# A change to a kernel

A Trainium2 kernel in raw Bass. Each change is traced through the code before it is run; then its result is given, and at the end why.

## The inputs

From the reference program:

~~~python
kernel_name = 'mk_xattn_ffn_d2_seqx_r8_957b13'
~~~

The reference program's inputs, by name, type and shape:

~~~text
x: float32 [4, 256, 256]
ctx_1024: float32 [4, 256, 128]
fside_BxSx2_0: float32 [4, 256, 2]
L0_xattn_Wq: float32 [256, 256]
L0_xattn_Wkv: float32 [128, 512]
L0_xattn_Wout: float32 [256, 256]
L0_xattn_bout: float32 [256]
L0_ffn_router_weight: float32 [16, 256]
L0_ffn_e_bias: float32 [16]
L0_ffn_w_up: float32 [16, 256, 128]
L0_ffn_w_down: float32 [16, 128, 256]
L0_ffn_shared_up: float32 [256, 512]
L0_ffn_shared_down: float32 [512, 256]
L1_xattn_Wq: float32 [256, 256]
L1_xattn_bq: float32 [256]
L1_xattn_Wk: float32 [128, 256]
L1_xattn_bk: float32 [256]
L1_xattn_Wv: float32 [128, 256]
L1_xattn_bv: float32 [256]
L1_xattn_Wkv_dca: float32 [128, 512]
L1_xattn_bkv_dca: float32 [512]
L1_xattn_qn_w: float32 [16]
L1_xattn_qn_b: float32 [16]
L1_xattn_kn_w: float32 [16]
L1_xattn_kn_b: float32 [16]
L1_xattn_kn_dca_w: float32 [16]
L1_xattn_kn_dca_b: float32 [16]
L1_xattn_Wo: float32 [256, 256]
L1_xattn_bo: float32 [256]
L1_ffn_gate_w: float32 [60, 256]
L1_ffn_shared_gate_w: float32 [1, 256]
L1_ffn_w13: float32 [60, 352, 256]
L1_ffn_w2: float32 [60, 256, 176]
L1_ffn_se_gate_up_w: float32 [1408, 256]
L1_ffn_se_down_w: float32 [256, 704]
~~~

## The kernel

This version passes the check below. Parts that the changes do not touch are left out, as marked.

~~~python
from contextlib import ExitStack
import numpy as np
import concourse.bass as bass
from concourse import mybir
from concourse.alu_op_type import AluOpType as ALU
ACT = mybir.ActivationFunctionType
F32 = mybir.dt.float32
BF16 = mybir.dt.bfloat16
U32 = mybir.dt.uint32
AX_X = mybir.AxisListType.X
P = 128
D = 256
KD = D // P
B = 4
S = 256
T = B * S
NT = T // P
QT = S // P
CD = 128
G = 8
# ... lines 21 to 24 left out
MAIN = S - DCA
# ... lines 26 to 47 left out
L0 = Layer("l0", 32, 1, float(1.0 / np.sqrt(np.float32(8))))
# ... lines 49 to 56 left out
class Mem:
    def __init__(self, nc, ctx):
        self.nc, self.ctx = nc, ctx
        self.stage_sems, self.old_sems = [], []
    def sb(self, name, shape, dt=F32, ctx=None):
        return (ctx or self.ctx).enter_context(self.nc.sbuf_tensor(name, shape, dt))
    def sem(self, name, ctx=None):
        s = (ctx or self.ctx).enter_context(self.nc.semaphore(name))
        if ctx is not None:
            self.stage_sems.append(s)
        return s
    def clear_sems(self, dve):
        for s in self.old_sems:
            dve.sem_clear(s)
        self.old_sems = []
def rsqrt_vector(nc, dve, chain, var, eps, work, root_in, root_out, turn=1):
    v, y, r, t = work
    if eps is not None:
# ... lines 75 to 83 left out
        ins = nc.vector.bn_stats(m.bn[:, i, :], m.xs[:, i, :])
    chain.link(ins)
    for i in range(NT):
        ins = nc.vector.bn_aggr(m.mv[:, i, :], m.bn[:, i, :])
# ... lines 88 to 95 left out
def transpose_tile(nc, m, bank, src):
    for c in range(KD):
        ins = nc.tensor.transpose(m.ps[:, bank, c * P:(c + 1) * P], src[:, c * P:(c + 1) * P], m.ident[:])
    return ins
def transposed_copy_biased(nc, m, i, bank, dst, bias):
    for c in range(KD):
        ins = nc.scalar.activation(dst[:, c, i * P:(i + 1) * P], m.ps[:, bank, c * P:(c + 1) * P], ACT.Identity,
                                   bias=bias[:, c:c + 1])
    return ins
def transposed_copy(nc, m, i, bank, dst):
    return nc.scalar.copy(dst[:, :, i * P:(i + 1) * P],
                          m.ps[:, bank, 0:D].rearrange("p (c t) -> p c t", c=KD))
def matmul_tile(nc, out, xT, i, w, bias=None, ones=None):
    for c in range(KD):
        ins = nc.tensor.matmul(out, xT[:, c, i * P:(i + 1) * P], w[:, c, :], start=(c == 0),
                               stop=(c == KD - 1 and bias is None))
    if bias is not None:
        ins = nc.tensor.matmul(out, ones, bias, start=False, stop=True)
# ... lines 114 to 127 left out
        ins = nc.tensor.transpose(m.ps[:, SPLIT_BANKS[s % SB], j * P:(j + 1) * P],
                                  tile[:, 4 * th + j, half * P:(half + 1) * P], m.ident[:])
    return ins
def split_writes(sp, m, stacks, s, part_dma):
    src, half, th = SPLITS[s]
    for part, rows in enumerate(Q_ROWS if src == "q" else K_ROWS):
        dst = stacks[src][half * P:(half + 1) * P, rows, th * SW:(th + 1) * SW]
        sp.dma_start(dst, bcast(m.part[:, s % SB, part, :], 1, dst.shape[1])
                     ).then_inc(part_dma[s % SB], 16)
def prep_l0(nc, m, io):
    lay = L0
# ... lines 139 to 157 left out
        ps = m.ps
# ... lines 159 to 243 left out
            act.wait_ge(ang_ready, 1)
            nc.scalar.activation(trig[:], ang[:], ACT.Sin).then_inc(trig_ready, 1)
            layernorm_scalar(nc, act, m, root_in, root_out)
            act.wait_ge(ones_set, 1)
            for i in range(NT):
                act.wait_ge(kv_ps, i + 1)
                nc.scalar.copy(m.v0[:, i, :, 0:lay.hd],
                               ps[:, 2 + i % 2, 0:D].rearrange("p (h e) -> p h e", h=32)).then_inc(v_copied, 1)
            for i in range(NT):
                if i == 3:
                    split_scalar(nc, act, m, K_SPLITS, split_ps, part_dma, hi_ready, rest_ready, mid_ready)
                act.wait_ge(xt_ps, i + 1)
                transposed_copy(nc, m, i, 2 + i % 2, m.xT).then_inc(xt_ready, 1)
            split_scalar(nc, act, m, Q_SPLITS, split_ps, part_dma, hi_ready, rest_ready, mid_ready)
        @block.gpsimd
        def _(pool):
            nc.gpsimd.memset(m.v1[:], 0.0)
            pool.wait_ge(ld_const, 32)
            nc.gpsimd.tensor_copy(m.ident_bf[:], m.ident[:])
            for n in range(2 * NT):
                if n == NT:
                    split_gpsimd(nc, pool, m, K_SPLITS, mid_ready, rest_ready, part_dma, lo_ready)
                i = n % NT
                dst = (m.k_tm if n < NT else m.q_tm)[:, i, :].rearrange("p (a e) -> p a e", e=2)
                sin = rot[:, n % 2, 0, :].rearrange("p (a e) -> p a e", e=2)
                cos = rot[:, n % 2, 1, :].rearrange("p (a e) -> p a e", e=2)
                pool.wait_ge(rot_ready, n + 1)
                nc.gpsimd.tensor_tensor(dst[:, :, 1], sin[:, :, 0], cos[:, :, 1], ALU.add).then_inc(rot_done, 1)
            split_gpsimd(nc, pool, m, Q_SPLITS, mid_ready, rest_ready, part_dma, lo_ready)
def split_scalar(nc, act, m, splits, split_ps, part_dma, hi_ready, rest_ready, mid_ready):
    def high(s):
        act.wait_ge(split_ps, s + 1)
        if s >= SB:
            act.wait_ge(part_dma[s % SB], 16 * WRITES * (s // SB))
        nc.scalar.copy(m.part[:, s % SB, 0, :], m.ps[:, SPLIT_BANKS[s % SB], :]).then_inc(hi_ready, 1)
    high(splits[0])
    for s in splits:
        if s + 1 in splits:
            high(s + 1)
        act.wait_ge(rest_ready, s + 1)
        nc.scalar.copy(m.part[:, s % SB, 1, :], m.rest[:, s % SB, :]).then_inc(mid_ready, 1)
def split_vector(nc, dve, m, splits, hi_ready, lo_ready, rest_ready):
    for s in splits:
        dve.wait_ge(hi_ready, s + 1)
        if s >= SB:
            dve.wait_ge(lo_ready, s - SB + 1)
        nc.vector.tensor_tensor(m.rest[:, s % SB, :], m.ps[:, SPLIT_BANKS[s % SB], :], m.part[:, s % SB, 0, :],
                                ALU.subtract).then_inc(rest_ready, 1)
def split_gpsimd(nc, pool, m, splits, mid_ready, rest_ready, part_dma, lo_ready):
    for s in splits:
        pool.wait_ge(rest_ready, s + 1)
        pool.wait_ge(mid_ready, s + 1)
        if s >= SB:
            pool.wait_ge(part_dma[s % SB], 16 * WRITES * (s // SB))
        nc.gpsimd.tensor_tensor(m.part[:, s % SB, 2, :], m.rest[:, s % SB, :], m.part[:, s % SB, 1, :],
                                ALU.subtract).then_inc(lo_ready, 1)
UNIT_BUFS = {"l0": 6, "l1": 4}
AHEAD = 2
PROBS = 4
LAG = 1
TURN_LAG = 2
def attention(nc, m, lay, io):
    U, GR, R, SH, W, hd = lay.units, lay.groups, lay.rows, lay.shifts, lay.vw, lay.hd
    cuts = ((0, S),) if SH == 1 else ((0, MAIN), (MAIN, S))
    v = m.v0 if lay is L0 else m.v1
    ps = m.ps
    CT = 4 // SH
    HG = 2 * CT
    NG = G // HG
# ... lines 313 to 318 stand in the diff
    with ExitStack() as ctx:
        def sem(n):
            return m.sem(lay.name + "a_" + n, ctx)
        qs = m.sb(lay.name + "_qs", [tiles[-1] + lay.krows, NBUF, GT, S], BF16, ctx)
        ks = m.sb(lay.name + "_ks", [tiles[-1] + lay.krows, NBUF, GT, S], BF16, ctx)
        prob = m.sb(lay.name + "_prob", [P, PROBS, 2, QT, S], ctx=ctx)
        mx = m.sb(lay.name + "_mx", [P, 2, QT, SH, G], ctx=ctx)
        neg = m.sb(lay.name + "_neg", [P, 2, QT, SH, 2, G], BF16, ctx)
        negT = m.sb(lay.name + "_negT", [2 * SH * G, 2, S], BF16, ctx)
        sumsT = m.sb(lay.name + "_sumsT", [P, 2, 2 * S], ctx=ctx)
        zero_row = m.rest[0:1, 0, 0:2 * S]
        rec = m.sb(lay.name + "_rec", [P, 2, QT, CT * SH], ctx=ctx)
        ctxv = m.sb(lay.name + "_ctxv", [P, 2, QT, CT * SH, hd], ctx=ctx)
        tok = m.rest[:, 1, :].rearrange("p (c q r) -> p c q r", c=2, q=QT)
        loaded = [sem(f"loaded{b}") for b in range(NBUF)]
        shifted = [sem(f"shifted{b}") for b in range(NBUF)]
        ones_ld, zero_row_set = m.ones_ld[lay.name], sem("zero_row_set")
        s_ps, s_max, step, neg_ready = sem("s_ps"), sem("s_max"), sem("step"), sem("neg_ready")
        negT_ps, negT_ready, t_ps, t_exp = sem("negT_ps"), sem("negT_ready"), sem("t_ps"), sem("t_exp")
        weighed, sums_copied, tok_ps, tok_used = sem("weighed"), sem("sums_copied"), sem("tok_ps"), sem("tok_used")
        inverted, weighted = sem("inverted"), sem("weighted")
        block = ctx.enter_context(nc.Block())
        def score_bank(n):
            return n % 3 * 2 if n < AHEAD * UP else 0
        def turn_at(n):
            past = n - TURN_LAG - (CT - 1)
            return past // CT * 2 + past % CT if past >= 0 and past % CT < 2 and past // CT * CT < PAIRS else None
        @block.sync
        def _(sp):
            def load(u, b):
                bt, g = u // GR, u % GR
                if g == 0 and bt % 2 == 0:
                    for a in (bt, bt + 1):
                        sp.wait_ge(m.part_dma[lay.name][a], 16 * WRITES * len(SPLITS) // SB)
                for dst, src in ((qs, "q"), (ks, "k")):
                    for k, row in enumerate(tiles):
                        dims = (g * G + k * GT) * hd
                        stack = m.stacks[lay.name][src][dims:dims + GT * hd, :, bt * S:(bt + 1) * S]
                        sp.dma_start(dst[row:row + R, b, :, :], stack.rearrange("(h d) j t -> (d j) h t", d=hd)
                                     ).then_inc(loaded[b], 16)
            def shift_rows(u, b):
                sp.wait_ge(negT_ready, u + 1)
                for k, row in enumerate(tiles):
                    for r in range(2 * SH):
                        sp.dma_start(qs[row + R + r:row + R + r + 1, b, :, :],
                                     negT[r * G + k * GT:r * G + (k + 1) * GT, b % 2, :]).then_inc(shifted[b], 16)
            for u in range(NBUF):
                load(u, u)
            for u in range(U):
                shift_rows(u, u % NBUF)
                if u >= AHEAD and u + NBUF - AHEAD < U:
                    n = u - AHEAD
                    sp.wait_ge(t_ps, UP * (n + 1))
                    load(n + NBUF, n % NBUF)
        @block.gpsimd
        def _(pool):
            nc.gpsimd.memset(zero_row, 0.0).then_inc(zero_row_set, 1)
            for b in range(NBUF):
                for row in tiles:
                    pool.dma_start(ks[row + R:row + lay.krows, b, :, :], io[lay.name + "_ones"][:, 0:GT, :]
                                   ).then_inc(ones_ld, 16)
            def normalise(c):
                gi = c // 2
                u = gi // NG
                bt, col = u // GR, (u % GR * G + gi % NG * HG) * hd
                sums = tok[:, c % 2, :, :].rearrange("p q (n r) -> p q n r", n=CT)[:, :, :, 0:W]
                sums = sums.rearrange("p q n (s e) -> p q n s e", s=SH)
                pool.wait_ge(inverted, c + 1)
                for q in range(QT):
                    dst = m.attn[:, bt * QT + q, col:col + HG * hd]
                    weight = bcast(rec[:, c % 2, q, :], 2, hd)
                    if SH == 1:
                        out = dst.rearrange("p (k c n e) -> p k c n e", k=2, c=2, n=2)[:, :, c % 2, :, :]
                        src = sums[:, q, :, 0, 0:hd].rearrange("p (k n) e -> p k n e", k=2)
                        weight = weight.rearrange("p (k n) e -> p k n e", k=2)
                    else:
                        out = ctxv[:, c % 2, q, :, :].rearrange("p (n s) e -> p n s e", s=SH)
                        src = sums[:, q, :, :, 0:hd]
                        weight = weight.rearrange("p (n s) e -> p n s e", s=SH)
                    ins = nc.gpsimd.tensor_tensor(out, src, weight, ALU.mult)
                ins.then_inc(weighted, 1)
                if SH == 2:
                    pool.wait_ge(weighted, c + 1)
                    parts = ctxv[:, c % 2, :, :, :].rearrange("p q (n s) e -> p q n s e", s=SH)
                    dst = m.attn[:, bt * QT:(bt + 1) * QT, col + c % 2 * CT * hd:col + (c % 2 + 1) * CT * hd]
                    nc.gpsimd.tensor_tensor(dst.rearrange("p q (n e) -> p q n e", e=hd),
                                            parts[:, :, :, 0, :], parts[:, :, :, 1, :], ALU.add)
            for n in range(PAIRS + TURN_LAG + 1):
                if turn_at(n) is not None:
                    normalise(turn_at(n))
        @block.tensor
        def _(pe):
            turned = [0]
            maxed = [0]
            def scores(n):
# ... lines 414 to 430 stand in the diff
                    pe.wait_ge(negT_ready, u)
                if turned[0]:
                    pe.wait_ge(tok_used, turned[0])
                out = ps[0:2 * SH * G, 7, 384:512].bitcast(BF16)
                for qt in range(QT):
                    ins = nc.tensor.transpose(out[:, qt * P:(qt + 1) * P],
                                              neg[:, u % 2, qt, :, :, :].rearrange("p s k g -> p (s k g)"),
                                              m.ident_bf[:])
                ins.then_inc(negT_ps, 1)
                maxed[0] += 1
            def shifted_scores(n):
                u, i = n // UP, n % UP
                b = u % NBUF
                if i == 0:
                    pe.wait_ge(shifted[b], 32 * SH * RT * (u // NBUF + 1))
                if n >= 2:
                    pe.wait_ge(t_exp, n - 1)
                for kt in range(QT):
                    for k in range(2):
                        _, row, col = lay.place(i, k)
                        ins = nc.tensor.matmul(ps[:, 2 + 2 * (n % 2) + k, kt * S:(kt + 1) * S],
                                               ks[row:row + lay.krows, b, col, kt * P:(kt + 1) * P],
                                               qs[row:row + lay.krows, b, col, :], start=True, stop=True)
                ins.then_inc(t_ps, 1)
            def values(c):
                pe.wait_ge(t_exp, CT * (c + 1) // 2)
                if c % 2 == 0 and c >= 2:
                    pe.wait_ge(sums_copied, c // 2)
                for kt in range(QT):
                    for j in range(CT):
                        n, k = CT // 2 * c + j % (CT // 2), j // (CT // 2)
                        head = n // UP % GR * G + lay.place(n % UP, k)[0]
                        row = j * P // CT
                        ins = nc.tensor.matmul(ps[row:row + W, 6, (c % 2) * S:(c % 2 + 1) * S],
                                               v[:, n // UP // GR * QT + kt, head, :], prob[:, n % PROBS, k, kt, :],
                                               start=(kt == 0), stop=(kt == QT - 1))
                ins.then_inc(weighed, 1)
            def token_sums(c):
                gi = c // 2
                pe.wait_ge(sums_copied, gi + 1)
                if c >= 1:
                    pe.wait_ge(tok_used, c)
                pe.wait_ge(negT_ready, maxed[0])
                for q in range(QT):
                    ins = nc.tensor.transpose(ps[:, 7, q * P:(q + 1) * P],
                                              sumsT[:, gi % 2, (c % 2) * S + q * P:(c % 2) * S + (q + 1) * P],
                                              m.ident[:])
                ins.then_inc(tok_ps, 1)
                turned[0] += 1
            pe.wait_ge(zero_row_set, 1)
            nc.tensor.matmul(ps[:, 6, :], m.ones_row[:], zero_row, start=True, stop=True)
            for n in range(AHEAD * UP):
                scores(n)
                if n == UP:
                    transposed_maxima(0)
            pe.wait_ge(ones_ld, 16 * RT * NBUF)
            for n in range(PAIRS + TURN_LAG + 1):
                if n + AHEAD * UP < PAIRS:
                    scores(n + AHEAD * UP)
                if n < PAIRS:
                    shifted_scores(n)
                    if n % UP == 0 and n // UP + 1 < U:
                        transposed_maxima(n // UP + 1)
                if n >= LAG and (n - LAG + 1) % (CT // 2) == 0 and n - LAG < PAIRS:
                    values((n - LAG + 1) // (CT // 2) - 1)
                if turn_at(n) is not None:
                    token_sums(turn_at(n))
        @block.vector
        def _(dve):
            m.clear_sems(dve)
            chain = Chain(dve, step)
# ... lines 502 to 507 stand in the diff
                    ins = nc.vector.reduce_max(
                        mx[:, u % 2, :, s, first:second + 1:second - first].rearrange("p q k -> p k q"),
# ... lines 510 to 516 stand in the diff
                                                   -1.0, None, ALU.mult))
                for q in range(QT):
                    ins = nc.vector.scalar_tensor_tensor(neg[:, u % 2, q, :, 1, :], mx[:, u % 2, q, :, :], -1.0,
                                                         neg[:, u % 2, q, :, 0, :], ALU.mult, ALU.subtract)
                ins.then_inc(neg_ready, 1)
            def inverses(c):
                dve.wait_ge(tok_used, c + 1)
                if c >= 2:
                    dve.wait_ge(weighted, c - 1)
                sums = tok[:, c % 2, :, :].rearrange("p q (n r) -> p q n r", n=CT)[:, :, :, 0:W]
                nc.vector.reciprocal(rec[:, c % 2, :, :].rearrange("p q (n s) -> p q n s", s=SH),
                                     sums.rearrange("p q n (s e) -> p q n s e", s=SH)[:, :, :, :, hd]
                                     ).then_inc(inverted, 1)
            for n in range(AHEAD * UP):
                maxima(n)
                if n % UP == UP - 1:
                    negated(n // UP)
            for n in range(PAIRS + TURN_LAG + 1):
                if n + AHEAD * UP < PAIRS:
                    maxima(n + AHEAD * UP)
                    if n % UP == UP - 1:
                        negated(n // UP + AHEAD)
                if turn_at(n) is not None:
                    inverses(turn_at(n))
        @block.scalar
        def _(act):
            def maxima_rows(u):
                act.wait_ge(negT_ps, u + 1)
                if u >= 2:
                    act.wait_ge(shifted[(u - 2) % NBUF], 32 * SH * RT * ((u - 2) // NBUF + 1))
                nc.scalar.copy(negT[:, u % 2, :], ps[0:2 * SH * G, 7, 384:512].bitcast(BF16)
                               ).then_inc(negT_ready, 1)
            def exponentials(n):
                act.wait_ge(t_ps, n + 1)
                if n >= PROBS:
                    act.wait_ge(weighed, 2 * (n - PROBS) // CT + 1)
                nc.scalar.activation(prob[:, n % PROBS, :, :, :].rearrange("p h k q -> p (h k q)"),
                                     ps[:, 2 + 2 * (n % 2):4 + 2 * (n % 2), :].rearrange("p b n -> p (b n)"),
                                     ACT.Exp, scale=lay.scale).then_inc(t_exp, 1)
            def copied_sums(gi):
                act.wait_ge(weighed, 2 * (gi + 1))
                if gi >= 2:
                    act.wait_ge(tok_ps, 2 * (gi - 1))
                nc.scalar.copy(sumsT[:, gi % 2, :], ps[:, 6, :]).then_inc(sums_copied, 1)
            def token_copy(c):
                act.wait_ge(tok_ps, c + 1)
                if c >= 2:
                    act.wait_ge(weighted, c - 1)
                nc.scalar.copy(tok[:, c % 2, :, :].rearrange("p q r -> p (q r)"), ps[:, 7, 0:QT * P]
                               ).then_inc(tok_used, 1)
            maxima_rows(0)
            for n in range(PAIRS + TURN_LAG + 1):
                if n < PAIRS:
                    exponentials(n)
                    if n % UP == 0 and n // UP + 1 < U:
                        maxima_rows(n // UP + 1)
                if n >= CT and n % CT == 0 and n <= PAIRS:
                    copied_sums(n // CT - 1)
                if turn_at(n) is not None:
                    token_copy(turn_at(n))
def attention_output(nc, m, name, w_dram, b_dram, v_bias=None):
    with ExitStack() as ctx:
        def sem(n):
            return m.sem(name + n, ctx)
        w = m.sb(name + "w", [P, KD, D], ctx=ctx)
        b = m.sb(name + "b", [P, D], ctx=ctx)
        ld, bias_ld, bias_added = (sem(n) for n in ("ld", "bias_ld", "bias_added"))
        at_ps, at_ready, out_ps, out_used = (sem(n) for n in ("at_ps", "at_ready", "out_ps", "out_used"))
        block = ctx.enter_context(nc.Block())
        @block.sync
        def _(sp):
            sp.dma_start(w[:], w_dram.rearrange("(c p) n -> p c n", p=P)).then_inc(ld, 16)
            sp.dma_start(b[:], b_dram.partition_broadcast(P)).then_inc(bias_ld, 16)
        @block.tensor
        def _(pe):
            for i in range(NT + 1):
                if i < NT:
                    if i >= 2:
                        pe.wait_ge(at_ready, i - 1)
                    transpose_tile(nc, m, i % 2, m.attn[:, i, :]).then_inc(at_ps, 1)
                if i == 1:
                    pe.wait_ge(ld, 16)
                if i >= 1:
                    t = i - 1
                    pe.wait_ge(at_ready, t + 1)
# ... lines 602 to 605 left out
        def _(act):
            for i in range(NT):
                act.wait_ge(at_ps, i + 1)
                ins = (transposed_copy(nc, m, i, i % 2, m.xT) if v_bias is None else
# ... lines 610 to 620 left out
def rounds(eng, n, body):
# ... lines 622 to 624 left out
    elif n > 3:
# ... lines 626 to 632 left out
GRP, GSZ = 4, 4
def route_l0(nc, m, io):
    with ExitStack() as ctx:
# ... lines 636 to 642 left out
        top, second, t0, gsum = (sb(n, [NT * GRP]) for n in ("top", "second", "t0", "gsum"))
        later = sb("later", [GRP, GRP])
        more, same = sb("more", [NT, GRP, GRP]), sb("same", [NT, GRP, GRP])
# ... lines 646 to 673 left out
        def _(dve):
# ... lines 675 to 685 left out
            v.tensor_tensor(second[:], hi[:, :, 0], hi[:, :, 1], ALU.min)
            link(v.tensor_tensor(t0[:], lo[:, :, 0], lo[:, :, 1], ALU.max))
            link(v.tensor_tensor(gsum[:], second[:], t0[:], ALU.max))
            link(v.tensor_tensor(second[:], gsum[:], top[:], ALU.add))
            gs = second[:].rearrange("p (i g) -> p i g", g=GRP)
# ... lines 691 to 696 left out
            link(v.tensor_reduce(rank[:], same[:], AX_X, ALU.add))
# ... lines 698 to 708 left out
            link(v.tensor_reduce(den[:], biased[:], AX_X, ALU.add))
# ... lines 710 to 720 left out
        ins = matmul_tile(nc, m.ps[:, 2, i * n:(i + 1) * n], m.xT, i, w)
# ... lines 722 to 724 left out
        ins = nc.vector.max(top8[:, i, :], values[:, i, :])
    link(ins)
    for i in range(NT):
        ins = nc.vector.max_index(idx8[:, i, :], top8[:, i, :], values[:, i, :])
# ... lines 729 to 735 left out
def experts_l0(nc, m, io):
    with ExitStack() as ctx:
# ... lines 738 to 748 left out
        def _(sp):
            for g in range(1, NG):
# ... lines 751 to 754 left out
                if g <= PAIRS:
                    load_weights(sp, m, io, 2 * (g - 1))
        @block.tensor
        def _(pe):
            def hidden(n, slot, half, loads, first):
                if half == 0:
                    pe.wait_ge(loaded[slot], 32 * loads)
                if not first:
# ... lines 763 to 767 left out
            def outputs(n, slot, half, first):
                pe.wait_ge(hid_done, n + 1)
                for t in range(4):
                    if not first:
# ... lines 772 to 775 left out
            def body(g, first, last):
                for k in range(4):
                    n = 4 * g + k
                    if not (last and k == 3):
                        hidden(n + 1, ((k + 1) // 2) % 2, (k + 1) % 2, g + 1 + (k == 3), first and k == 0)
                    outputs(n, k // 2, k % 2, first and k == 0)
            rounds(pe, NG, body)
        @block.scalar
        def _(act):
            def body(g, first, last):
                for k in range(4):
                    n = 4 * g + k
                    act.wait_ge(up_ps, n + 1)
                    if not (first and k < 2):
# ... lines 790 to 793 left out
        def _(pool):
            def body(g, first, last):
                for k in range(4):
                    n = 4 * g + k
                    pool.wait_ge(relu_done, n + 1)
                    if not (first and k < 2):
# ... lines 800 to 804 left out
        def _(dve):
            def body(g, first, last):
# ... lines 807 to 817 left out
def key_groups(k_side):
    return ((0, MAIN, KN), (MAIN, S, KDN)) if k_side else ((0, S, QN),)
def by_batch(tile):
    return tile.rearrange("p (b t) -> p b t", t=S)
# ... lines 822 to 825 left out
        ins = nc.tensor.transpose(m.ps[:, SPLIT_BANKS[s % SB], j * P:(j + 1) * P],
                                  tile[:, 4 * th + j, half * P:(half + 1) * P], m.ident[:])
    return ins
def split1_high(nc, m, s):
    for lo, hi, which in key_groups(s in K_SPLITS):
        ins = nc.scalar.activation(by_batch(m.part[:, s % SB, 0, :])[:, :, lo:hi],
# ... lines 832 to 835 left out
def split1_rest(nc, m, s):
    for lo, hi, which in key_groups(s in K_SPLITS):
        ins = nc.vector.scalar_tensor_tensor(by_batch(m.rest[:, s % SB, :])[:, :, lo:hi],
                                             by_batch(m.ps[:, SPLIT_BANKS[s % SB], :])[:, :, lo:hi],
                                             m.norm_T[:, NORM_W[which]:NORM_W[which] + 1],
                                             by_batch(m.part[:, s % SB, 0, :])[:, :, lo:hi], ALU.mult, ALU.subtract)
    return ins
def split1_mid(nc, m, s):
    for lo, hi, which in key_groups(s in K_SPLITS):
        ins = nc.scalar.activation(by_batch(m.part[:, s % SB, 1, :])[:, :, lo:hi],
# ... lines 846 to 848 left out
def split1_low(nc, m, s):
    for lo, hi, which in key_groups(s in K_SPLITS):
        ins = nc.vector.scalar_tensor_tensor(by_batch(m.part[:, s % SB, 2, :])[:, :, lo:hi],
                                             by_batch(m.rest[:, s % SB, :])[:, :, lo:hi],
                                             m.norm_T[:, NORM_B[which]:NORM_B[which] + 1],
                                             by_batch(m.part[:, s % SB, 1, :])[:, :, lo:hi], ALU.add, ALU.subtract)
    return ins
def centre_heads(nc, link, rows, sums):
    n = rows.shape[1] * L1.heads
    split = rows.rearrange("p a (h e) -> p (a h) e", h=L1.heads)
    link(nc.vector.tensor_reduce(sums[:, 0:n], split, AX_X, ALU.add))
    link(nc.vector.tensor_scalar(sums[:, 0:n], sums[:, 0:n], 1.0 / L1.hd, None, ALU.mult))
    return nc.vector.tensor_tensor(split, split, bcast(sums[:, 0:n], 2, L1.hd), ALU.subtract)
def prep_kv1(nc, m, io):
    lay, H, hd = L1, L1.heads, L1.hd
    kc = m.attn
    with ExitStack() as ctx:
# ... lines 866 to 869 left out
        kw, vw, sums = sb("kw", [4, D]), sb("vw", [2, D]), sb("sums", [4 * H])
        pmask = sb("pmask", [QT, 2])
# ... lines 872 to 880 left out
        part_dma, l0_part_dma = m.part_dma[lay.name], m.part_dma[L0.name]
        ps = m.ps
# ... lines 883 to 922 left out
        def _(dve):
# ... lines 924 to 926 left out
            tail = m.ctxT[:].rearrange("p (b s) -> p b s", b=B)[:, :, MAIN:S]
# ... lines 928 to 932 left out
            def sum_squares(n):
                dve.wait_ge(squared, n + 1)
                v.tensor_reduce(hvar[:, n, :], sq[:, n % 2, :].rearrange("p (h e) -> p h e", h=H), AX_X, ALU.add
# ... lines 936 to 1000 left out
def prep_q1(nc, m, io):
    lay, H, hd = L1, L1.heads, L1.hd
    with ExitStack() as ctx:
# ... lines 1004 to 1015 left out
        ps = m.ps
# ... lines 1017 to 1040 left out
        def _(dve):
# ... lines 1042 to 1044 left out
            def sum_squares(n):
                dve.wait_ge(squared, n + 1)
                v.tensor_reduce(hvar[:, n, :], sq[:, n % 2, :].rearrange("p (h e) -> p h e", h=H), AX_X, ALU.add
# ... lines 1048 to 1122 left out
EARLY = 12
RING = 24
PAIRS = EARLY // 2
# ... lines 1126 to 1150 left out
def further_blocks(nc, link, m, over_cmp, over_f, incl):
    v, iota = nc.vector, m.iota
    link(v.tensor_tensor(over_cmp[:], bcast(incl[:], 1, OVER), bcast(iota[:, 0:OVER], 2, E1), ALU.is_le))
    link(v.tensor_reduce(over_f[:, 1:1 + OVER], over_cmp[:], AX_X, ALU.add))
# ... lines 1155 to 1158 left out
def route_shared_l1(nc, m, io):
    with ExitStack() as ctx:
# ... lines 1161 to 1193 left out
        ps = m.ps
        block = ctx.enter_context(nc.Block())
        @block.sync
        def _(sp):
# ... lines 1198 to 1213 left out
            for q in range(PAIRS, RING // 2):
# ... lines 1215 to 1340 left out
        def _(dve):
# ... lines 1342 to 1353 left out
            link(v.tensor_reduce(top[:], lg, AX_X, ALU.max))
            v.tensor_tensor(hot[:, 0, :, :], lg, bcast(top[:], 2, E1), ALU.subtract).then_inc(exp_in, 1)
            dve.wait_ge(exp_out, 1)
            link(v.tensor_reduce(total[:], hot[:, 1, :, :], AX_X, ALU.add))
# ... lines 1358 to 1371 left out
            link(v.tensor_reduce(extra[:], many, AX_X, ALU.add))
# ... lines 1373 to 1382 left out
            link(v.tensor_reduce(picked[:], hot[:], AX_X, ALU.add))
# ... lines 1384 to 1404 left out
def routed_l1(nc, m, io):
    with ExitStack() as ctx:
# ... lines 1407 to 1419 left out
        ps = m.ps
# ... lines 1421 to 1427 left out
        def _(sp):
            def loads(first, last):
                for b in range(max(first, RING), last, 2):
# ... lines 1431 to 1437 left out
        def _(pool):
# ... lines 1439 to 1448 left out
            def run(first, last):
                for b in range(first, first + FETCH):
                    fetch(b)
                for b in range(first, last):
# ... lines 1453 to 1460 left out
        def _(pe):
# ... lines 1462 to 1485 left out
                    ins = nc.tensor.transpose(ps[0:HC, 2 + b % 2, c * P:(c + 1) * P],
                                              hid[:, b % 2, c * HC:(c + 1) * HC], m.ident[:])
                ins.then_inc(ht_ps, 1)
            def outputs(b):
                _, w2, s = ring_slot(m, b)
                pe.wait_ge(ht_done, b + 1)
                if b >= 2:
                    pe.wait_ge(y_done, b - 1)
                for c in range(2):
                    ins = nc.tensor.matmul(ps[:, 4 + b % 2, 0:D], hidT[:, b % 2, c * P:(c + 1) * P], w2[:, s, c, :],
                                           start=(c == 0), stop=(c == 1))
                ins.then_inc(y_ps, 1)
            def run(first, last):
                for b in range(first, first + 3):
                    turn_x(b)
                gate_up(first)
                gate_up(first + 1)
                turn_hid(first)
                for b in range(first, last):
                    if b + 3 < last:
                        turn_x(b + 3)
                    if b + 2 < last:
                        gate_up(b + 2)
                    if b + 1 < last:
                        turn_hid(b + 1)
                    outputs(b)
            all_rounds(pe, run)
        @block.scalar
        def _(act):
            def copy_x(b):
                act.wait_ge(xt_ps, b + 1)
                if b >= 4:
                    act.wait_ge(gu_ps, b - 3)
                nc.scalar.copy(xgT[:, b % 4, :], ps[:, 6 + b % 2, 0:D]).then_inc(xt_done, 1)
            def silu(b):
                act.wait_ge(gu_ps, b + 1)
                if b >= 2:
                    act.wait_ge(hid_done, b - 1)
                nc.scalar.activation(act_g[:, b % 2, :], ps[:, b % 2, 0:I1], ACT.Silu).then_inc(silu_done, 1)
            def run(first, last):
                for b in range(first, first + 3):
                    copy_x(b)
                silu(first)
                silu(first + 1)
                for b in range(first, last):
                    act.wait_ge(ht_ps, b + 1)
                    if b >= 2:
                        act.wait_ge(y_ps, b - 1)
                    nc.scalar.copy(hidT[:, b % 2, :], ps[0:HC, 2 + b % 2, 0:2 * P]).then_inc(ht_done, 1)
                    if b + 3 < last:
                        copy_x(b + 3)
                    if b + 2 < last:
                        silu(b + 2)
            all_rounds(act, run)
        @block.vector
        def _(dve):
            def multiply(b):
                dve.wait_ge(silu_done, b + 1)
                if b >= 2:
# ... lines 1545 to 1550 stand in the diff
                for b in range(first, last):
                    if b + 2 < last:
                        multiply(b + 2)
                    dve.wait_ge(y_ps, b + 1)
                    if b >= YBUF:
                        dve.wait_ge(y_sent[b % YBUF], 16 * (b // YBUF))
                    nc.vector.tensor_scalar(yb[:, b % YBUF, :], ps[:, 4 + b % 2, 0:D], m.row_w[:, b:b + 1], None,
                                            ALU.mult).then_inc(y_done, 1)
            all_rounds(dve, run)
def combine_and_store(nc, m, out):
    with ExitStack() as ctx:
        def sem(n):
            return m.sem("cs_" + n, ctx)
        yt = m.sb("cs_yt", [P, NT, TOP1, D], ctx=ctx)
        fetched = [sem(f"fetched{i}") for i in range(NT)]
        upper_sum, step, total = sem("upper_sum"), sem("step"), sem("total")
        block = ctx.enter_context(nc.Block())
        tiles = m.y_rows[0:ROWS, :].rearrange("(j i p) d -> i p j d", i=NT, p=P)
        out_tiles = out.rearrange("b (i p) d -> (b i) p d", p=P)
        @block.sync
        def _(sp):
            for i in range(NT):
                sp.dma_start(yt[:, i, :, :], tiles[i]).then_inc(fetched[i], 16)
            for i in range(NT):
                sp.wait_ge(total, i + 1)
                sp.dma_start(out_tiles[i], m.xs[:, i, :]).then_inc(m.stored, 16)
            sp.wait_ge(m.stored, 16 * NT)
        @block.gpsimd
        def _(pool):
            for i in range(NT):
                pool.wait_ge(fetched[i], 16)
                nc.gpsimd.tensor_tensor(yt[:, i, 2, :], yt[:, i, 2, :], yt[:, i, 3, :], ALU.add).then_inc(upper_sum, 1)
        @block.vector
        def _(dve):
            link = Chain(dve, step).link
            for i in range(NT):
                dve.wait_ge(fetched[i], 16)
                link(nc.vector.tensor_tensor(m.xs[:, i, :], m.xs[:, i, :], yt[:, i, 0, :], ALU.add))
                link(nc.vector.tensor_tensor(m.xs[:, i, :], m.xs[:, i, :], yt[:, i, 1, :], ALU.add))
                dve.wait_ge(upper_sum, i + 1)
                nc.vector.tensor_tensor(m.xs[:, i, :], m.xs[:, i, :], yt[:, i, 2, :], ALU.add).then_inc(total, 1)
def build(nc, io, out):
    with ExitStack() as ctx:
        m = Mem(nc, ctx)
        m.xs = m.sb("xs", [P, NT, D])
        m.xn = m.sb("xn", [P, NT, D])
        m.xT = m.sb("xT", [P, KD, T])
        m.bn = m.sb("bn", [P, NT, 6])
        m.mv = m.sb("mv", [P, NT, 2])
        m.rstd = m.sb("rstd", [P, 4, NT])
        m.ident = m.sb("ident", [P, P])
        m.ident_bf = m.sb("ident_bf", [P, P], BF16)
        m.ones_row = m.sb("ones_row", [1, P])
        m.comb = m.sb("comb", [P, NT, X0])
        m.gate = m.sb("gate", [P, NT])
        m.ew13 = m.sb("ew13", [P, EARLY, KD, 2 * I1])
        m.ew2 = m.sb("ew2", [HC, EARLY, 2, D])
        m.ew_loaded = [m.sem(f"ew_loaded{j}") for j in range(RING // 2)]
        m.x_sent, m.stored = m.sem("x_sent"), m.sem("stored")
        m.part_dma = {lay.name: [m.sem(f"{lay.name}_part_dma{b}") for b in range(SB)] for lay in (L0, L1)}
        m.ones_ld = {lay.name: m.sem(lay.name + "_ones_ld") for lay in (L0, L1)}
        m.row, m.row_w = m.sb("row", [P, BLOCKS], U32), m.sb("row_w", [P, BLOCKS])
        m.over = m.sb("over", [1, 1 + OVER], U32)
        m.x_rows = nc.dram_tensor("x_rows", [ROWS + BLOCKS, D], F32, kind="Internal").ap()
        m.y_rows = nc.dram_tensor("y_rows", [ROWS + BLOCKS, D], F32, kind="Internal").ap()
        m.ps = ctx.enter_context(nc.psum_tensor("ps", [P, 8, 512], F32))
        m.stacks = {lay.name: {n: nc.dram_tensor(f"{lay.name}_{n}_stacks", [D, PARTS, T], BF16, kind="Internal").ap()
                               for n in ("q", "k")} for lay in (L0, L1)}
        with ExitStack() as scope:
            m.ctxT = m.sb("ctxT_sb", [CD, T], ctx=scope)
            m.k_tm = m.sb("k_tm", [P, NT, D], ctx=scope)
            m.q_tm = m.sb("q_tm", [P, NT, D], ctx=scope)
            m.attn = m.sb("attn", [P, NT, D], ctx=scope)
            m.rest = m.sb("rest", [P, SB, SW], ctx=scope)
            m.part = m.sb("part", [P, SB, 3, SW], BF16, ctx=scope)
            m.v1 = m.sb("v1", [P, NT, L1.heads, L1.vw], ctx=scope)
            m.norm_T, m.vb_T = m.sb("norm_T", [P, 6], ctx=scope), m.sb("vb_T", [P, KD], ctx=scope)
            with ExitStack() as early:
                m.qw = m.sb("qw", [P, KD + 1, D], ctx=early)
                with ExitStack() as layer:
                    m.v0 = m.sb("v0", [P, NT, L0.heads, L0.hd + 1], ctx=layer)
                    prep_l0(nc, m, io)
                    prep_kv1(nc, m, io)
                    m.old_sems, m.stage_sems = m.stage_sems, []
                    attention(nc, m, L0, io)
                attention_output(nc, m, "o0_", io["L0_xattn_Wout"], io["L0_xattn_bout"])
                m.old_sems, m.stage_sems = m.stage_sems, []
                with ExitStack() as layer:
                    m.f0_up = m.sb("f0_up", [P, 2, KD, I0], ctx=layer)
                    m.f0_down = m.sb("f0_down", [P, 2, D], ctx=layer)
                    m.f0_loaded = [m.sem(f"f0_loaded{j}", layer) for j in range(2)]
                    route_l0(nc, m, io)
                    experts_l0(nc, m, io)
                prep_q1(nc, m, io)
            attention(nc, m, L1, io)
            attention_output(nc, m, "o1_", io["L1_xattn_Wo"], io["L1_xattn_bo"], m.vb_T)
        with ExitStack() as scope:
# ... lines 1648 to 1653 stand in the diff
def host_layout(inputs):
    io = {n: np.ascontiguousarray(a) for n, a in inputs.items()}
    io["ctxT"] = np.ascontiguousarray(np.asarray(io.pop("ctx_1024")).reshape(T, CD).T)
    io["ident"] = np.eye(P, dtype=np.float32)
    io["ones_row"] = np.ones((1, P), np.float32)
    io["l0_ones"] = np.ones((2, G, S), np.float32)
    keys = np.arange(S) < MAIN
    io["l1_ones"] = np.broadcast_to(np.stack([keys, keys, ~keys, ~keys])[:, None, :], (4, G, S)).astype(np.float32)
    io["pmask"] = np.ascontiguousarray(np.stack([keys, ~keys]).astype(np.float32).reshape(2, QT, P).transpose(2, 1, 0))
    io["iota"] = np.arange(P, dtype=np.float32)
    io["later"] = np.tril(np.ones((GRP, GRP), np.float32), -1)
    io["L0_router_T"] = np.ascontiguousarray(io["L0_ffn_router_weight"].T)
    up, down = io.pop("L0_ffn_shared_up"), io.pop("L0_ffn_shared_down")
    io["L0_up"] = np.concatenate([io.pop("L0_ffn_w_up"), up.reshape(D, SH0, I0).transpose(1, 0, 2)])
    io["L0_down"] = np.concatenate([io.pop("L0_ffn_w_down"), down.reshape(SH0, I0, D)])
    wmain = np.concatenate([io.pop("L1_xattn_Wk"), io.pop("L1_xattn_Wv")], axis=1)
    bmain = np.concatenate([io.pop("L1_xattn_bk"), io.pop("L1_xattn_bv")])[None]
    io["L1_wmain"], io["L1_bmain"] = (
        np.ascontiguousarray(a.reshape(-1, L1.heads, 2, L1.hd).transpose(0, 2, 1, 3).reshape(-1, 2 * D))
        for a in (wmain, bmain))
    norm = [io.pop("L1_xattn_" + n + "_" + a) for n in ("qn", "kn", "kn_dca") for a in ("w", "b")]
    io["L1_norm_T"] = np.ascontiguousarray(np.stack([np.tile(a, P // L1.hd) for a in norm], axis=1))
    io["L1_vb_T"] = np.ascontiguousarray(np.stack([io["L1_bmain"][0, D:], io["L1_xattn_bkv_dca"][D:]]
                                                  ).reshape(2, KD, P).transpose(2, 0, 1))
    io["L1_gates_T"] = np.concatenate([io.pop("L1_ffn_gate_w"), io.pop("L1_ffn_shared_gate_w")]).T.copy()
    gate_up, down = io.pop("L1_ffn_se_gate_up_w"), io.pop("L1_ffn_se_down_w")
    w13 = gate_up.reshape(2, SH1, I1, D).transpose(1, 0, 2, 3).reshape(SH1, 2 * I1, D)
    io["L1_shared_w13"] = w13.transpose(0, 2, 1).copy()
    io["L1_shared_w2"] = down.T.reshape(SH1, I1, D).copy()
    io["L1_w13"] = io.pop("L1_ffn_w13").transpose(0, 2, 1).copy()
    io["L1_w2"] = io.pop("L1_ffn_w2").transpose(0, 2, 1).copy()
    dest = np.arange(ROWS, dtype=np.float32).reshape(TOP1, NT, P) - ROWS
    io["dest"] = np.ascontiguousarray(dest.transpose(2, 0, 1))
    io["empty"] = np.arange(ROWS, ROWS + BLOCKS, dtype=np.float32)
    io["upper"] = np.triu(np.ones((P, P), np.float32), 1)
    return io
def kernel(**inputs):
    import concourse.bacc as bacc
    from concourse.bass_utils import run_bass_kernel_spmd
    arrays = host_layout(inputs)
    nc = bacc.Bacc("TRN2", target_bir_lowering=False, num_devices=1)
    io = {n: nc.dram_tensor("in_" + n, a.shape, mybir.dt.from_np(a.dtype), kind="ExternalInput").ap()
          for n, a in arrays.items()}
    out = nc.dram_tensor("out_x", (B, S, D), F32, kind="ExternalOutput").ap()
    build(nc, io, out)
    r = run_bass_kernel_spmd(nc, [{"in_" + n: a for n, a in arrays.items()}], core_ids=[0])
    return r.results[0]["out_x"]
~~~

## The check

Each version is built for the chip and then run in the instruction-level simulator with its race detector on. The run must end, and the outputs must be finite and agree with the reference within bounds. A version can fail by a data race, a semaphore race, a deadlock, NaN or inf, wrong values, a read of memory that it has not written, or a refusal by the build. The simulator fills memory that was never written with NaN and refuses most reads of bytes that still belong to an earlier tile.

## Change 1, to the kernel above

~~~diff
--- before.py
+++ after.py
@@ -313,6 +313,7 @@
     UP = G // 2
     PAIRS = U * UP
     RT = lay.row_tiles
+    SPLIT = 2 if lay is L0 else 1
     NBUF = UNIT_BUFS[lay.name]
     tiles = [k * P // 2 for k in range(RT)]
     GT = G // RT
@@ -414,17 +415,21 @@
                 u, i = n // UP, n % UP
                 if i == 0:
                     pe.wait_ge(loaded[u % NBUF], 32 * RT * (u // NBUF + 1))
-                if n >= AHEAD * UP:
-                    pe.wait_ge(s_max, n)
-                elif n >= 3:
-                    pe.wait_ge(s_max, n - 2)
+                if n <= AHEAD * UP or SPLIT == 1:
+                    past = n if n >= AHEAD * UP else n - 2
+                    if past >= 1:
+                        pe.wait_ge(s_max, SPLIT * past)
                 for qt in range(QT):
+                    if n > AHEAD * UP and SPLIT == 2:
+                        pe.wait_ge(s_max, 2 * n + qt - 1)
                     for k in range(2):
                         _, row, col = lay.place(i, k)
-                        ins = nc.tensor.matmul(ps[:, score_bank(n) + k, qt * S:(qt + 1) * S],
+                        bank, part = (qt, k) if SPLIT == 2 else (k, qt)
+                        ins = nc.tensor.matmul(ps[:, score_bank(n) + bank, part * S:(part + 1) * S],
                                                qs[row:row + R, u % NBUF, col, qt * P:(qt + 1) * P],
                                                ks[row:row + R, u % NBUF, col, :], start=True, stop=True)
-                ins.then_inc(s_ps, 1)
+                    if SPLIT == 2 or qt == QT - 1:
+                        ins.then_inc(s_ps, 1)
             def transposed_maxima(u):
                 pe.wait_ge(neg_ready, u + 1)
                 if u >= 1:
@@ -502,6 +507,13 @@
             def maxima(n):
                 u, i = n // UP, n % UP
                 first, second = (lay.place(i, k)[0] for k in range(2))
+                if SPLIT == 2:
+                    for qt in range(QT):
+                        dve.wait_ge(s_ps, 2 * n + qt + 1)
+                        nc.vector.reduce_max(mx[:, u % 2, qt, 0, first:second + 1:second - first],
+                                             ps[:, score_bank(n) + qt, :].rearrange("p (k t) -> p k t", k=2), AX_X
+                                             ).then_inc(s_max, 1)
+                    return
                 dve.wait_ge(s_ps, n + 1)
                 pair = ps[:, score_bank(n):score_bank(n) + 2, :].rearrange("p k (q t) -> p k q t", q=QT)
                 for s, (lo, hi) in enumerate(cuts):
@@ -510,7 +522,7 @@
                         pair[:, :, :, lo:hi], AX_X)
                 ins.then_inc(s_max, 1)
             def negated(u):
-                dve.wait_ge(s_max, UP * (u + 1))
+                dve.wait_ge(s_max, SPLIT * UP * (u + 1))
                 if u >= 2:
                     dve.wait_ge(negT_ps, u - 1)
                 chain.link(nc.vector.tensor_scalar(neg[:, u % 2, :, :, 0, :], mx[:, u % 2, :, :, :],
@@ -1545,6 +1557,7 @@
                     dve.wait_ge(ht_ps, b - 1)
                 nc.vector.tensor_tensor(hid[:, b % 2, :], act_g[:, b % 2, :], ps[:, b % 2, I1:2 * I1], ALU.mult
                                         ).then_inc(hid_done, 1)
+            m.clear_sems(dve)
             def run(first, last):
                 multiply(first)
                 multiply(first + 1)
@@ -1648,6 +1661,7 @@
             m.ew13b = m.sb("ew13b", [P, RING - EARLY, KD, 2 * I1], ctx=scope)
             m.ew2b = m.sb("ew2b", [HC, RING - EARLY, 2, D], ctx=scope)
             m.iota = m.sb("iota", [P, P], ctx=scope)
+            m.old_sems, m.stage_sems = m.stage_sems, []
             route_shared_l1(nc, m, io)
             routed_l1(nc, m, io)
         combine_and_store(nc, m, out)
~~~

### Trace

1. The hunks in order.
   - `SPLIT` is 2 for L0 and 1 for L1.
   - `scores` changes its `s_max` thresholds. For L0 it maps `qt` to the bank and `k` to the 256-column half, and increments `s_ps` once per `qt`.
   - `maxima` for L0 does two `reduce_max`, one per bank, each incrementing `s_max`.
   - `negated` waits for `SPLIT * UP * (u + 1)`.
   - `routed_l1` gains `m.clear_sems(dve)` on the Vector queue.
   - `build` moves `stage_sems` into `old_sems` before `route_shared_l1`.

2. L0 sizes. `Layer("l0", 32, 1, ...)` gives 32 heads of 8, so SH = 1, CT = 4, HG = 8, NG = 1 and UP = 4. With four groups and four batches there are 16 units, so PAIRS = 64 and AHEAD * UP = 8. `score_bank` gives 0, 2, 4, 0, 2, 4, 0, 2 for n = 0..7 and 0 from n = 8.

3. Does a score overwrite a bank whose maxima are unread?
   - n = 0..2: `past = n - 2` is at most 0, so there is no wait, and the banks are fresh pairs.
   - n = 3: the wait is 2, so both reductions of pair 0 are done before banks 0 and 1 are rewritten.
   - n = 7: the wait is 10, so pairs 0..4 are done. Its banks 2 and 3 were last used by pair 4.
   - n = 8: the wait is 16, which is everything so far.
   - n = 9: qt 0 waits for 17 (pair 8 bank 0) and qt 1 for 18 (pair 8 bank 1).
   - n = 63: the waits are 125 and 126, the two increments of pair 62.
   
   All Vector increments are made by one in-order queue. The thresholds are exact.

4. Do the other side's counts agree? `dve.wait_ge(s_ps, 2 * n + qt + 1)` gives 1 and 2 at n = 0, 19 and 20 at n = 9, and 127 and 128 at n = 63. Each `qt` increments after its k = 1 matmul, and the Trainium skill's TensorE page says matmuls complete in program order, so the k = 0 half has landed too. `negated(0)` waits for 8 and `negated(15)` for 128 = 2 * 64. No deadlock appears: scores n = 9 needs only pair 8's maxima, whose scores were issued one loop trip earlier.

5. Layout of the reductions. The bank for `qt` holds k = 0 in columns 0:256 and k = 1 in 256:512. The view `(k t) -> k t` with k = 2 reduces to two numbers. The output `mx[:, u % 2, qt, 0, first:second + 1:second - first]` takes two heads. `cuts` for L0 is `((0, S),)`, so shift 0 is the only one. One PSUM tensor input in fp32 with an SBUF output is legal for the Vector engine. `start=True` of k = 1 clears bits over the bank, but both matmuls are single-shot and the k = 0 data stays. Values are as before.

6. Can `mx` be overwritten too early? `maxima(8)` of unit 2 writes slot 0, last read by `negated(0)`, which is followed on the queue by maxima 4..7 and then `negated(1)`. Between them `negated(1)` waits for `s_max` at 16, which Vector's own reductions raise, the last of them issued after those reads. As before, that wait takes in every reduction of pairs 0..7, and each reduction is held behind a semaphore wait on TensorE.

7. Vector reads against TensorE writes. Vector may read bank 0 (qt 0 of n) while TensorE writes bank 1 (qt 1 of n). These are different banks. At n = 9 TensorE rewrites bank 0 while Vector reads bank 1, again apart. `shifted_scores(0)` on banks 2 and 3 comes after `scores(8)`, which waited for 16, so the early score banks are free. This pairing closes.

8. TensorE against TensorE. Before, `score_bank(n) + k` gave each `k` its own bank. Now k = 0 and k = 1 of one `qt` go to the same bank with all 128 output partitions, back to back and with no wait between. Do their operands start in different row tiles? `_, row, col = lay.place(i, k)` is defined in the left-out lines, so its rows must be inferred from users.

9. The users. `tiles = [k * P // 2 for k in range(RT)]` gives rows 0 and 64 when RT = 2, and `load` puts heads `g * G + k * GT` onward in tile k, four heads each. In L0, `values` and `normalise` pair output as `(k c n e)` with k = 2, c = 2, n = 2, so the head is 4k + i. That is the split of heads 0..3 at row 0 and 4..7 at row 64. L1's `normalise` writes two adjacent heads per column group, so there the head is 2i + k. The stride-four numbering in L0 fits RT = 2, with `k` choosing the row tile. `shifted_scores` also keeps a separate bank per `k`. RT itself is not printed, so this is strong inference rather than proof.

10. Consequence. R is hd times the parts axis `j`, whose size is `PARTS`. `m.part` has 3 parts, giving 24 rows, so each score matmul occupies one 32-row strip, at 0 or at 64. The Trainium skill's TensorE page says matmuls in different row groups run concurrently, about 4 ns apart. Its PSUM page says two TensorE writes from different row tiles of one tiling mode into one bank and quadrant raise `PSUM_COLLISION`, and that software must synchronise them. At n = 0, qt = 0 writes k = 0 from row 0 to bank 0 columns 0:256 and k = 1 from row 64 to bank 0 columns 256:512. No semaphore wait falls between them. The same holds for all 64 pairs. In-order completion does not separate the overlapping streams.

11. The semaphore clears. At the new assignment `stage_sems` holds stages closed before `route_shared_l1`. The clear runs in `routed_l1`, after another stage's block. If allocation reissued one of those numbers in between, the clear would hit a live semaphore. The allocator's order is not shown. The L1 attention already clears L0 attention's semaphores after intervening stages have allocated their own, which shows the same lag but does not decide the new set. `clear_sems` empties the list, so nothing is cleared twice. No printed line makes a failure here.

12. Other neighbours. `values` still writes bank 6 and transposes bank 7, both untouched. L1 with SPLIT = 1 has thresholds n, or n - 2 from 3, as before, and its bank mapping `(k, qt)` is unchanged.

13. Weighing. Counts, layout and Vector ordering hold. The fault with support is the loss of one bank per row tile in L0 scores, met at the first score pair if RT is 2 and the detector follows row tiles. The clear is a lesser risk. The forecast is a PSUM bank conflict between two unordered TensorE writes, with real doubt because `place` and `row_tiles` are left out.

Verdict before the run: it fails with a data race (chance of passing: 45 in 100).

### Result

The version failed with a data race.

~~~text
PsumBankConflict: PSUM bank conflict (core 0): PE WRITE(ps) and the earlier PE WRITE(ps) both use PSUM bank 0, partitions 0-31, and nothing orders them: the earlier instruction is PE instruction #122 and engine PE is only synchronized with PE instructions through #120. PSUM collision: two Tensor Engine matmuls from different row tiles (stationary operands at SBUF partitions 0 and 64, tiling mode 64x128) write the same PSUM bank quadrant (partitions 0-127 and 0-127) without ordering. The PE array runs different row tiles of one tiling mode concurrently; on trn2 this is NRT error 1004 (PSUM_COLLISION) at 4 or more fp32 columns per matmul and silently wrong sums at 1-2 columns.
Prior Instruction I-1146 :  PE Matmult wait:S[l0a_loaded0]>=64 out=[dt.float32@ps_set:[[4096, 128], [1, 256]]] in=[dt.bfloat16@l0_ks_set:[[6144, 48], [1, 256]], dt.bfloat16@l0_qs_set:[[6144, 48], [1, 128]]] start_tensor_calc=True stop_tensor_calc=True tile_size=(64, 128) tile_position=(0, 0) 
Current Instruction I-1147 :  PE Matmult out=[dt.float32@ps_set+256:[[4096, 128], [1, 256]]] in=[dt.bfloat16@l0_ks_set+393216:[[6144, 48], [1, 256]], dt.bfloat16@l0_qs_set+393216:[[6144, 48], [1, 128]]] start_tensor_calc=True stop_tensor_calc=True tile_size=(64, 128) tile_position=(64, 0)  update:S[l0a_s_ps]++1
~~~

## Trying a fix

Steps 8 to 10 found this fault. I-1146 (k = 0, SBUF partition 0) and I-1147 (k = 1, partition 64) write bank 0 at columns 0 and 256. A repair must give each k its own bank; splitting maxima by k keeps the bank-wise hand-over.

~~~diff
--- before.py
+++ after.py
@@ -420,14 +420,13 @@
                     if past >= 1:
                         pe.wait_ge(s_max, SPLIT * past)
-                for qt in range(QT):
+                for k in range(2):
                     if n > AHEAD * UP and SPLIT == 2:
-                        pe.wait_ge(s_max, 2 * n + qt - 1)
-                    for k in range(2):
-                        _, row, col = lay.place(i, k)
-                        bank, part = (qt, k) if SPLIT == 2 else (k, qt)
-                        ins = nc.tensor.matmul(ps[:, score_bank(n) + bank, part * S:(part + 1) * S],
+                        pe.wait_ge(s_max, 2 * n + k - 1)
+                    _, row, col = lay.place(i, k)
+                    for qt in range(QT):
+                        ins = nc.tensor.matmul(ps[:, score_bank(n) + k, qt * S:(qt + 1) * S],
                                                qs[row:row + R, u % NBUF, col, qt * P:(qt + 1) * P],
                                                ks[row:row + R, u % NBUF, col, :], start=True, stop=True)
-                    if SPLIT == 2 or qt == QT - 1:
+                    if SPLIT == 2 or k == 1:
                         ins.then_inc(s_ps, 1)
             def transposed_maxima(u):
@@ -509,8 +508,8 @@
                 first, second = (lay.place(i, k)[0] for k in range(2))
                 if SPLIT == 2:
-                    for qt in range(QT):
-                        dve.wait_ge(s_ps, 2 * n + qt + 1)
-                        nc.vector.reduce_max(mx[:, u % 2, qt, 0, first:second + 1:second - first],
-                                             ps[:, score_bank(n) + qt, :].rearrange("p (k t) -> p k t", k=2), AX_X
+                    for k, head in enumerate((first, second)):
+                        dve.wait_ge(s_ps, 2 * n + k + 1)
+                        nc.vector.reduce_max(mx[:, u % 2, :, 0, head],
+                                             ps[:, score_bank(n) + k, :].rearrange("p (q t) -> p q t", q=QT), AX_X
                                              ).then_inc(s_max, 1)
                     return
~~~

Each score bank now receives one k, so row tiles 0 and 64 never share it. Both semaphores still gain two per L0 pair, and 2 * n + k - 1 guards exactly bank k of the previous pair. L1 changes only matmul order. The reduction writes QT strided values of one head. The remaining doubt is mostly the added clear in routed_l1, which the first failure may have hidden. Chance of passing: 82 in 100.

The patched version passed the check.

The run confirms that one bank per `k` closes the conflict and that the added clear in `routed_l1` passes; the patched version was not run on a chip. The patch cures the fault and keeps the bank-wise hand-over, now per `k` instead of per `qt`. It gives up the alternation of row tiles between successive L0 score matmuls. The reordering of L1 was not needed, and no run tested it alone. The try says that a repair must give each `k` its own bank, which is too strict: a semaphore wait that orders the second `k` after the first would also end the conflict. That `k` picks the row tile in every L0 pair rests on the left-out `place`; the message shows it only for the first.

## Why change 1 failed

The rule comes from the message and from the Trainium skill's PSUM page: two TensorE writes from different row tiles of one tiling mode may not use one bank and quadrant unordered, even at disjoint columns. Before the change, `ps[:, score_bank(n) + k, ...]` protected these lines, since the bank followed `k` and so the row tile. A chip would be harmed too: the page measures error 1004 at four or more fp32 columns, and each matmul here writes 256.

The trace in hindsight. Steps 8 to 10 decided it, by the right cause. Step 10 is false in "giving 24 rows, so each score matmul occupies one 32-row strip": the message shows 48 partitions per operand and tiling mode 64x128, so `R` is 48, six parts at `hd` 8, and each matmul takes a 64-row tile. The collision stands all the same.

Step 9 rested on the left-out `place` and `row_tiles`; the message confirms starts 0 and 64 at the first pair, which settles that doubt. Step 11 left the semaphore clear open. The patched version keeps both `m.clear_sems(dve)` in `routed_l1` and the new `old_sems` assignment, and it passes, so the check finds no second fault there. The counts of steps 3 and 4 carry over with `k` in place of `qt`.

To carry over. When a change remaps which PSUM bank a matmul writes, check that matmuls of one tiling mode whose operands start in different row tiles do not write the same bank and 32-partition quadrant unless a wait or an explicit drain orders them, even if their columns are disjoint.
